# A change to a kernel

A Trainium2 kernel in raw Bass. Each change is traced through the code before it is run; then its result is given, and at the end why.

## The inputs

The reference program's inputs, by name, type and shape:

~~~text
L0_attn_hidden_states: float32 [2, 2048, 256]
L0_attn_Wq: float32 [256, 256]
L0_attn_bq: float32 [256]
L0_attn_Wqa: float32 [256, 16]
L0_attn_bqa: float32 [16]
L0_attn_Wk: float32 [256, 256]
L0_attn_bk: float32 [256]
L0_attn_Wka: float32 [256, 16]
L0_attn_bka: float32 [16]
L0_attn_Wt: float32 [256, 256]
L0_attn_bt: float32 [256]
L0_ffn_norm_weight: float32 [256]
L0_ffn_router_w: float32 [8, 256]
L0_ffn_sw1: float32 [256, 1024]
L0_ffn_sb1: float32 [1024]
L0_ffn_sw2: float32 [1024, 256]
L0_ffn_sb2: float32 [256]
L0_ffn_ew1: float32 [8, 256, 1024]
L0_ffn_eb1: float32 [8, 1024]
L0_ffn_ew2: float32 [8, 1024, 256]
L0_ffn_eb2: float32 [8, 256]
~~~

## The kernel

This version passes the check below. Parts that the changes do not touch are left out, as marked.

~~~python
from contextlib import ExitStack
import numpy as np
import concourse.bass as bass
from concourse import mybir
ALU = mybir.AluOpType
ACT = mybir.ActivationFunctionType
F32 = mybir.dt.float32
F32R = mybir.dt.float32r
BF16 = mybir.dt.bfloat16
I32 = mybir.dt.int32
U32 = mybir.dt.uint32
X = mybir.AxisListType.X
P = 128
D, KD = 256, 2
H, MH = 1024, 8
E = 8
NH = 16
B, S = 2, 2048
T = B * S
NT = T // P
# ... lines 21 to 34 left out
CW = 72
NP = 2 * NT
PAIRS = 8
# ... lines 38 to 65 left out
def build(nc, x, consts, attn, norm, bt, wpack, b1pack, b2pack, out):
    with ExitStack() as ctx:
        def sb(name, shape, dt=F32):
            return ctx.enter_context(nc.sbuf_tensor(name, shape, dt))
        def ps(name, shape):
            return ctx.enter_context(nc.psum_tensor(name, shape, F32))
        def sem(name):
            return ctx.enter_context(nc.semaphore(name))
        zs = nc.dram_tensor("token_in", [T, D], F32).ap()
        ys = nc.dram_tensor("token_out", [2 * T, D], F32).ap()
        x_sb = sb("x_sb", [P, NT, D])
        with ExitStack() as experts:
            w3 = experts.enter_context(nc.sbuf_tensor("w3", [P, 2, W2], F32R))
        with ExitStack() as projection:
            xlow = projection.enter_context(nc.sbuf_tensor("xlow", [P, SH, KD, 512], F32R))
        xT = sb("xT", [P, SH, KD, 512])
        cst = sb("cst", [P, C_ALL])
        nw = sb("nw", [P, KD])
        zscale = sb("zscale", [P, NT])
        dred = sb("dred", [P, B, KD])
        pq = sb("pq", [P, B, KD])
        pk = sb("pk", [P, B, KD])
        small = sb("small", [P, B, 8])
        mrow = sb("mrow", [1, B, 32])
        top = sb("top", [P, 8, NT])
        posm = sb("posm", [P, E, NT])
        sel = posm[:].rearrange("p e t -> p (e t)")[:, 0:P]
        own = posm[:].rearrange("p e t -> p (e t)")[:, P:P + 32]
        dtmp = posm[:].rearrange("p e t -> p (e t)")[:, P + 32:P + 32 + B * KD * NH].rearrange("p (b k h) -> p b k h", b=B, k=KD)
        half = posm[:].rearrange("p e t -> p (e t)")[:, P + 96:P + 104]
        cnt = sb("cnt", [P, 3, E])
        cum = sb("cum", [P, 3, E])
        ends = sb("ends", [P, 3, E])
        offs = sb("offs", [P, 3, E])
        edge = sb("edge", [P, 2, E])
        lift = sb("lift", [P, 2, E])
        half_u, whole_u, over = sb("half_u", [P, E]), sb("whole_u", [P, E]), sb("over", [P, E])
        base = sb("base", [P, 4])
        slots = sb("slots", [P, SLOTS + 2 * NBT + 4 * NCT])
        eid = sb("eid", [P, SLOTS], I32)
        pos = sb("pos", [P, 2, NT], U32)
        dst = sb("dst", [P, CW], U32)
        src = sb("src", [P, CW], U32)
        raw = sb("raw", [P, 2, W2])
        with ExitStack() as routing:
            routing.enter_context(nc.sbuf_tensor("two_slots", [P, 2, 2, W2], F32))
            unit_hot = [routing.enter_context(nc.sbuf_tensor(f"unit_hot{i}", [P, PAIRS, CW], BF16)) for i in range(2)]
            value_hot = [routing.enter_context(nc.sbuf_tensor(f"value_hot{i}", [P, PAIRS, 2, CW], BF16)) for i in range(2)]
# ... lines 114 to 121 stand in the diff
        b2s = sb("b2s", [P, D])
        with ExitStack() as routing:
            lane_hot = routing.enter_context(nc.sbuf_tensor("lane_hot", [P, 2, PAIRS, P], BF16))
        xin = sb("xin", [P, 2, 4, D])
        with ExitStack() as projection:
            projection.enter_context(nc.sbuf_tensor("mixes", [P, B, KD, D], F32))
            mhl = projection.enter_context(nc.sbuf_tensor("mhl", [P, 2, KD, D], F32R))
        fold = sb("fold", [P, 2, B, KD, D])
        gt = fold[:, 0]
        flat = fold[:].rearrange("p a b k d -> p (a b k d)")
        prob = flat[:, 0:B * 512].rearrange("p (b n) -> p b n", b=B)
        route = flat.rearrange("p (r n) -> p r n", r=8)
        pr, pr2, ra, oh1, oh2, oh = (route[:, i, :].rearrange("p (t e) -> p t e", e=E) for i in range(6))
        tot, inc = (route[:, i, :].rearrange("p (e t) -> p e t", e=E) for i in (6, 7))
        thr = route[:, 2, :].rearrange("p (e m) -> p e m", e=E)
        bcmp = flat[:, 0:(SLOTS + NBT + 2 * NCT) * E].rearrange("p (n e) -> p n e", e=E)
        late = flat[:, 4 * NT * E:]
        place = late[:, 0:2 * NP].rearrange("p (s n) -> p s n", s=2)
        part = late[:, 2 * NP:4 * NP].bitcast(U32).rearrange("p (s n) -> p s n", s=2)
        found = late[:, 4 * NP:4 * NP + 3 * CW].rearrange("p (s c) -> p s c", s=3)
        yo = flat[:, 0:4 * D].rearrange("p (r d) -> p r d", r=4)
        with ExitStack() as early:
            z_sb = early.enter_context(nc.sbuf_tensor("z_sb", [P, NT, D], F32))
            att = early.enter_context(nc.sbuf_tensor("att", [P, A_ALL], F32))
            cpair = early.enter_context(nc.sbuf_tensor("cpair", [P, B, D], F32R))
            one2 = early.enter_context(nc.sbuf_tensor("one2", [P, P], F32R))
            stats = early.enter_context(nc.sbuf_tensor("stats", [P, NT, 6], F32))
            ssum, sdif, sm2, mean, var, vare, rstd, nmr = (
                early.enter_context(nc.sbuf_tensor(name, [P, NT], F32))
                for name in ("ssum", "sdif", "sm2", "mean", "var", "vare", "rstd", "nmr"))
            gk = early.enter_context(nc.sbuf_tensor("gk", [P, KD, B, 32], F32))
            pool_sb = early.enter_context(nc.sbuf_tensor("pool_sb", [P, B, KD, NH], F32))
        xhl = sb("xhl", [P, KD, 2, 512], F32R)
        hid = sb("hid", [P, 4, 512])
        hhi = sb("hhi", [P, MH * 512], F32R)
        hlo = sb("hlo", [P, MH * 512], F32R)
        RING = 4
        ring = [xT[:, r].rearrange("p k n -> p (k n)").rearrange("p (k t d) -> p k t d", k=2, t=2) for r in range(RING)]
        psT = ps("psT", [P, 2, 512])
        psU = ps("psU", [P, 4, 512])
        psD = ps("psD", [P, 2, 512])
# ... lines 163 to 172 left out
        wka = att[:, A_WKA:A_WKA + KD * 32].rearrange("p (k n) -> p k n", k=KD)
        rw_in = att[:, A_RW:A_RW + KD * 32]
        rwT = posm[:].rearrange("p e t -> p (e t)")[:, 0:KD * 32].rearrange("p (k n) -> p k n", k=KD)
        hm = cst[:, C_HM:C_HM + KD * NH].rearrange("p (k h) -> p k h", k=KD)
        eye = cst[:, C_EYE:C_EYE + KD * D].rearrange("p (k n) -> p k n", k=KD)
        spare = xin[:].rearrange("p b t n -> p b (t n)")
        eT = spare[:, :, 0:512].rearrange("p b (i g h) -> p b i g h", i=4, g=4)
        pooled = spare[:, :, 512:512 + D]
        bt_bc = spare[:, 0, 768:768 + D]
        bqrep = spare[:, 1, 768:832].rearrange("p (k h) -> p k h", k=KD)
        aq = spare[:, 1, 832:896].rearrange("p (k h) -> p k h", k=KD)
        bk_ = spare[:, 1, 896:1024].rearrange("p (b k h) -> p b k h", b=B, k=KD)
        crow, chi = xin[0:2, 0, 0, 0:D], xin[0:2, 0, 1, 0:D]
        lgT = flat[:, 0:1024].rearrange("p (r n) -> p r n", r=2)
        x_rows = x.rearrange("b (p t) d -> b p t d", p=P)
        out_rows = out.rearrange("b (p t) d -> b p t d", p=P)
        def tiles_of(rows, a, z):
            b = a * B // NT
            return rows[b][:, a - b * NT // B:z - b * NT // B, :]
        zs_rows = zs.rearrange("(n p) d -> p n d", p=P)
        ys_rows = ys.rearrange("(k n p) d -> k p n d", k=2, p=P)
        lanes = cst[:, C_LANE:C_LANE + P].rearrange("p (o j) -> p o j", o=1)
        tiles = cst[:, C_TILE:C_TILE + NP].rearrange("p (n o) -> p n o", o=1)
        C_POOL, C_HEAD = 0, D
        C_FOLD, C_SB, C_SUM, C_MAX = 0, 2 * P, 2 * P, 3 * P
        def wide(ap, n):
            return ap.rearrange("p (o n) -> p o n", o=1).to_broadcast([ap.shape[0], P // n, n])
        first_loaded = [sem(f"first_loaded{n}") for n in range(CH)]
        x_loaded = [sem(f"x_loaded{c}") for c in range(NC)]
        cst_loaded, table_loaded, att_loaded, fold_loaded = sem("cst_loaded"), sem("table_loaded"), sem("att_loaded"), sem("fold_loaded")
        nw_loaded, bt_loaded, rw_ready = sem("nw_loaded"), sem("bt_loaded"), sem("rw_ready")
        raw_loaded = [sem("raw_loaded0"), sem("raw_loaded1")]
        b1_loaded, b2_loaded = [sem("b1_loaded0"), sem("b1_loaded1")], [sem("b2_loaded0"), sem("b2_loaded1")]
        w_hi = [sem("w1_hi"), sem("w2_hi")]
        w_lo = [sem("w1_lo"), sem("w2_lo")]
        xhi_ready, xlo_ready = sem("xhi_ready"), sem("xlo_ready")
        hhi_ready, hlo_ready, rank_read = sem("hhi_ready"), sem("hlo_ready"), sem("rank_read")
        xin_loaded = [sem("xin_loaded0"), sem("xin_loaded1")]
        z_stored = [sem(f"z_stored{i}") for i in range(4)]
        unit_hot_ready, lane_hot_ready, value_hot_ready = sem("unit_hot_ready"), sem("lane_hot_ready"), sem("value_hot_ready")
        found_ps = sem("found_ps")
# ... lines 214 to 220 stand in the diff
        xnT_ps, xnT_ready = sem("xnT_ps"), sem("xnT_ready")
        fold_ps, aq_ready = sem("fold_ps"), sem("aq_ready")
        def by_batch(name):
            return [sem(f"{name}{b}") for b in range(B)]
        score_ps, rowmax_ready, rowmaxT_ps = by_batch("score_ps"), by_batch("rowmax_ready"), by_batch("rowmaxT_ps")
        headmax_ready, max_ps, bias_ready = by_batch("headmax_ready"), by_batch("max_ps"), by_batch("bias_ready")
        prob_ready, probT_ps, probT_ready = by_batch("prob_ready"), by_batch("probT_ps"), by_batch("probT_ready")
        pooled_ps, rsum_ready, pooled_div = by_batch("pooled_ps"), by_batch("rsum_ready"), by_batch("pooled_div")
        pooledT_ps, pooled_sb, headed_ps = by_batch("pooledT_ps"), by_batch("pooled_sb"), by_batch("headed_ps")
        gk_ready, key_ps, key_ready = by_batch("gk_ready"), by_batch("key_ps"), by_batch("key_ready")
        mix_ready, m_ps, m_ready, crow_ready = by_batch("mix_ready"), by_batch("m_ps"), by_batch("m_ready"), by_batch("crow_ready")
        proj_ps, x1_ready = sem("proj_ps"), sem("x1_ready")
        xhigh_ready, xlow_ready = sem("xhigh_ready"), sem("xlow_ready")
        m_low, crow_ps = by_batch("m_low"), by_batch("crow_ps")
        var2_ready, zscale_ready = sem("var2_ready"), sem("zscale_ready")
        z_even, z_odd, zT_ps, zT_ready = sem("z_even"), sem("z_odd"), sem("zT_ps"), sem("zT_ready")
        nmr2_ready = sem("nmr2_ready")
        logits_sb, lgT_ps = sem("logits_sb"), sem("lgT_ps")
        logits_ps, el_ready, onehot_ready = sem("logits_ps"), sem("el_ready"), sem("onehot_ready")
        rank_ps, routed = sem("rank_ps"), sem("routed")
        up_ps, hid_ready, down_done, out_done = sem("up_ps"), sem("hid_ready"), sem("down_done"), sem("out_done")
        blkT_ps = sem("blkT_ps")
        combined_half = sem("combined_half")
        token_rows = [sem(f"token_rows{r}") for r in range(RING)]
        combined, out_stored = sem("combined"), sem("out_stored")
        kinds = "S" * SA + PATTERN + "S" * SZ
        NG = len(kinds)
        nrow = [ROWS[k] for k in kinds]
        steps = [4 if k == "C" else 2 * ROWS[k] for k in kinds]
        G0 = [sum(steps[:g]) for g in range(NG + 1)]
        L0 = [sum(2 * r for r in nrow[:g]) for g in range(NG + 1)]
        lows_before = [L0[g] + max(0, j - 2 if kinds[g] == "C" else j) for g in range(NG) for j in range(steps[g])]
        Q0 = [sum(nrow[:g]) for g in range(NG + 1)]
        use = [min(max(g - SA + 1, 0), SLOTS + 1) for g in range(NG)]
        nth = [kinds[:g].count(kinds[g]) for g in range(NG)]
        late_w1 = [g > 0 and kinds[g - 1] + kinds[g] == "CA" for g in range(NG)]
        slot_of = [nth[g] + {"A": 0, "B": NA, "C": NA + NBT}[kinds[g]] for g in range(SA, SA + SLOTS)]
        unit_of = [{"A": 4 * nth[g], "B": 4 * NA + 2 * nth[g], "C": 4 * NA + 2 * NBT + nth[g]}[kinds[g]]
                   for g in range(SA, SA + SLOTS)]
        high_by_dve = [j < 4 if g == 0 else kinds[g] in "BC" or (g >= SA + SLOTS and j % 4 == 3) for g in range(NG) for j in range(2 * nrow[g])]
        casts = [sum(high_by_dve[:i + 1]) for i in range(L0[NG - 1] + 2 * nrow[-1])]
# ... lines 262 to 267 left out
        def _(sp):
# ... lines 269 to 294 left out
            def down_bias(u, e):
                two = b2pack[e:e + 1, :] if isinstance(e, int) else b2pack[bass.ds(e, 1), :]
                sp.dma_start(b2[:, u % 2, :], two.to_broadcast([P, D])).then_inc(b2_loaded[u % 2], 16)
# ... lines 298 to 307 left out
            def store_rows(n):
                t = 2 * n
                sp.wait_ge(combined, 2 * n + 2)
                if t >= 4 * SA:
                    sp.wait_ge(out_done, Q0[SA + SLOTS] + t - 4 * SA + 2)
# ... lines 313 to 323 left out
            for j in range(SLOTS):
# ... lines 325 to 331 left out
                sp.wait_ge(out_done, Q0[g])
# ... lines 333 to 348 left out
        def _(pool):
# ... lines 350 to 364 left out
            def scatter(j, q):
                n = Q0[SA + j] - Q0[SA] + q
                y = unit_of[j] + q
                pool.wait_ge(out_done, Q0[SA + j] + q + 1)
# ... lines 369 to 385 left out
        def _(pe):
            mm = nc.tensor.matmul
            def busy(bank, n):
                for _ in range(n):
                    mm(bank, ident, cst[:, 0:256], start=True, stop=True)
# ... lines 391 to 403 left out
            def fold_query():
                pe.wait_ge(fold_loaded, 16)
                for k in range(KD):
                    for n in range(KD):
                        mm(psD[:, 0, C_FOLD + k * P:C_FOLD + (k + 1) * P], wqT[:, n, k * P:(k + 1) * P], wide(wqa[:, n, :], 32),
                           start=(n == 0), stop=(n == KD - 1))
                for g in range(4):
                    for n in range(KD):
                        last = mm(psD[32 * g:32 * g + 32, 0, C_SB:C_SB + P], wqa[:, n, :],
                                  att[:, A_BQ + n:A_BQ + n + 1].to_broadcast([P, P]), start=(n == 0), stop=(n == KD - 1))
                last.then_inc(fold_ps, 1)
            def fold_key(b):
                pe.wait_ge(gk_ready[b], 1)
                for k in range(KD):
                    for n in range(KD):
                        mm(psD[:, b, C_FOLD + k * P:C_FOLD + (k + 1) * P], wkT[:, n, k * P:(k + 1) * P], wide(gk[:, n, b, :], 32),
                           start=(n == 0), stop=(n == KD - 1))
                for g in range(4):
                    for n in range(KD):
                        last = mm(psD[32 * g:32 * g + 32, b, C_SB:C_SB + P], gk[:, n, b, :],
                                  att[:, A_BK + n:A_BK + n + 1].to_broadcast([P, P]), start=(n == 0), stop=(n == KD - 1))
                last.then_inc(key_ps[b], 1)
            def score(b, r):
# ... lines 427 to 431 left out
                for k in range(KD):
                    for g in range(4):
                        n = 4 * b + g
                        last = mm(psU[32 * g:32 * g + 32, b, :], aq[:, k, :] if r == 0 else bk_[:, b, k, :],
                                  xT[:, n, k, :], start=(k == 0), stop=(k == KD - 1))
                last.then_inc(score_ps[b], 1)
            def turn_max(b, r):
                pe.wait_ge(rowmax_ready[b], r + 1)
                nc.tensor.transpose(psD[0:1, b, 0:P], small[:, b, 1:2], ident).then_inc(rowmaxT_ps[b], 1)
            def spread_max(b, r):
                pe.wait_ge(headmax_ready[b], r + 1)
                for g in range(4):
                    last = mm(psD[32 * g:32 * g + 32, b, C_MAX:C_MAX + P], mrow[0:1, b, :], ones[0:1, 0:P],
# ... lines 445 to 451 left out
            def pool_rows(b, r):
                pe.wait_ge(probT_ready[b], r + 1)
                for j in range(4):
                    for g in range(4):
                        mm(psD[32 * g:32 * g + 32, b, C_POOL:C_POOL + D], eT[:, b, j, g, :],
                           z_sb[:, b * (S // P) + 4 * g + j, :], start=(j == 0), stop=(j == 3))
                mm(psD[:, b, C_SUM:C_SUM + P], sel, small[:, b, 5:6].to_broadcast([P, P]), start=True, stop=True).then_inc(pooled_ps[b], 1)
            def turn_pooled(b, r):
                pe.wait_ge(pooled_div[b], r + 1)
                for k in range(KD):
                    last = nc.tensor.transpose(psD[:, b, C_POOL + k * P:C_POOL + (k + 1) * P],
                                               pooled[:, b, k * P:(k + 1) * P], ident)
                last.then_inc(pooledT_ps[b], 1)
            def project_pooled(b, r):
# ... lines 466 to 468 left out
                for n in range(KD):
                    for k in range(KD):
                        last = mm(psD[:, b, C_HEAD + n * P:C_HEAD + (n + 1) * P], wmat[:, k, n * P:(n + 1) * P],
                                  wide(pool_sb[:, b, k, :], NH), start=(k == 0), stop=(k == KD - 1))
                last.then_inc(headed_ps[b], 1)
            def mix(b):
                pe.wait_ge(mix_ready[b], 1)
                for k in range(KD):
                    for n in range(KD):
                        last = mm(psU[:, b, k * D:(k + 1) * D], wqT[:, n, k * P:(k + 1) * P], gt[:, b, n, :],
                                  start=(n == 0), stop=(n == KD - 1))
                last.then_inc(m_ps[b], 1)
                for n in range(KD):
                    last = mm(psD[0:32, b, 0:D], bqrep[:, n, :], gt[:, b, n, :], start=(n == 0), stop=(n == KD - 1))
                last.then_inc(crow_ps[b], 1)
            proj_bank = [2 * ((q + 1) % 2) if q < NT // 4 else q % 4 for q in range(NT // 2)]
            def project(q):
# ... lines 486 to 491 left out
                pair = psU[:, proj_bank[q], :].rearrange("p (t n) -> p t n", t=2)
# ... lines 493 to 495 left out
                for tt in range(2):
                    for k in range(KD):
                        mm(pair[:, tt, :], xhigh[b][:, n % 4, k, cols[tt]], mhl[:, 0, k, :], start=(tt == 0 and k == 0), stop=False)
                pe.wait_ge(xlow_ready, n + 1)
                for tt in range(2):
                    for k in range(KD):
                        mm(pair[:, tt, :], xlow[:, n, k, cols[tt]], mhl[:, 0, k, :], start=False, stop=False)
                if q % (NT // 4) == 0:
                    pe.wait_ge(m_low[b], 1)
                for tt in range(2):
                    for k in range(KD):
                        mm(pair[:, tt, :], xhigh[b][:, n % 4, k, cols[tt]], mhl[:, 1, k, :], start=False, stop=False)
                if q % (NT // 4) == 0:
                    pe.wait_ge(crow_ready[b], 1)
                last = mm(pair, one2[:, :], cpair[:, b:b + 1, :].to_broadcast([P, 2, D]), start=False, stop=True)
# ... lines 511 to 521 left out
            def router(b):
                pe.wait_ge(zT_ready, (b + 1) * NT // 4)
                pe.wait_ge(rw_ready, 1)
                for k in range(KD):
                    for g in range(4):
                        n = 4 * b + g
                        last = mm(psD[32 * g:32 * g + 32, b, :], rwT[:, k, :], xT[:, n, k, :],
                                  start=(k == 0), stop=(k == KD - 1))
                last.then_inc(logits_ps, 1)
            def ranks():
                pe.wait_ge(onehot_ready, 1)
                mm(psT[:, 1, 0:NT * E], tri_hot[:, 0, :], ones_hot[:], start=True, stop=True)
                mm(psT[:, 1, NT * E:2 * NT * E], tri_hot[:, 1, :], ones_hot[:], start=True, stop=True).then_inc(rank_ps, 1)
# ... lines 535 to 542 left out
            def find(i):
                pe.wait_ge(lane_hot_ready, i + 1)
                pe.wait_ge(value_hot_ready, i + 1)
                for n in range(PAIRS):
                    last = mm(psT[:, 0, 0:2 * CW], lane_hot[:, i % 2, n, :],
# ... lines 548 to 550 left out
            def up_rows(g):
                slot = 2 * use[g] % 4
                pe.wait_ge(w_lo[0], use[g] + 1)
                pe.wait_ge(xlo_ready, g + 1)
                for j in range(2):
                    n = G0[g] + j
                    pe.wait_ge(hid_ready, n - 3)
                    acc = psU[:, n % 4, :]
                    cols = [slice(k * H + j * 512, k * H + (j + 1) * 512) for k in range(KD)]
                    for k in range(KD):
                        mm(acc, xhl[:, k, 0, 0:P], whi[slot][:, cols[k]], start=(k == 0), stop=False)
                        mm(acc, xhl[:, k, 0, 0:P], wlo[slot][:, cols[k]], start=False, stop=False)
                    for k in range(KD):
                        last = mm(acc, xhl[:, k, 1, 0:P], whi[slot][:, cols[k]], start=False, stop=(k == KD - 1))
                    last.then_inc(up_ps, 1)
            def turn_hidden(g):
                for j in range(2):
                    n = G0[g] + 2 + j
                    pe.wait_ge(hid_ready, n - 1)
                    for i in range(4):
                        last = nc.tensor.transpose(psU[:, n % 4, i * P:(i + 1) * P], hid[:, (n - 2) % 4, i * P:(i + 1) * P], ident)
                    last.then_inc(up_ps, 1)
            def up(g, slot, groups=None):
                pe.wait_ge(xhi_ready, g + 1)
                rows, per = nrow[g] * P, 4 // nrow[g]
                for j in groups or range(2 * nrow[g]):
                    n = G0[g] + j
                    if n >= 4:
                        pe.wait_ge(hid_ready, n - 3)
                    for i in range(per):
                        acc = psU[:, n % 4, i * rows:(i + 1) * rows]
                        cols = [slice(k * H + (j * per + i) * P, k * H + (j * per + i + 1) * P) for k in range(KD)]
                        for k in range(KD):
                            mm(acc, whi[slot][:, cols[k]], xhl[:, k, 0, 0:rows], start=(k == 0), stop=False)
                        for k in range(KD):
                            mm(acc, wlo[slot][:, cols[k]], xhl[:, k, 0, 0:rows], start=False, stop=False)
                        if j == 0 and i == 0:
                            pe.wait_ge(xlo_ready, g + 1)
                        for k in range(KD):
                            last = mm(acc, whi[slot][:, cols[k]], xhl[:, k, 1, 0:rows], start=False, stop=(k == KD - 1))
                    last.then_inc(up_ps, 1)
            def down(g, slot):
                rows = nrow[g] * P
                for q in range(nrow[g]):
# ... lines 595 to 601 stand in the diff
                    def high(c):
                        if q == 0 and c * rows % 512 == 0:
                            j = c * rows // 512
                            if high_by_dve[L0[g] + j]:
                                pe.wait_ge(hhi_ready, casts[L0[g] + j])
# ... lines 607 to 618 stand in the diff
                        high(c)
                    if q == nrow[g] - 1 and kinds[g + 1:g + 2] == "C":
                        turn_hidden(g + 1)
                    for c in range(early):
                        rest(c)
                    for c in range(first, MH):
                        high(c)
                    for c in range(early, MH):
                        last = rest(c)
                    last.then_inc(down_done, 1)
                    if g == 0 and q == 2:
                        ranks()
                    if g == FIND:
                        find(1 + q)
                    if g == FIND + 1 and q < 2:
                        find(6 + q)
            pe.wait_ge(fill_ready, 1)
            for _ in range(18):
                mm(psU[:, 3, 0:256], flat[:, 0:P], flat[:, 0:256], start=True, stop=True)
            pe.wait_ge(cst_loaded, 16)
            for q in range(4):
                turn_rows(q)
            fold_query()
            for q in range(4, 8):
                turn_rows(q)
            score(0, 0)
            busy(psU[:, 3, 0:256], 1)
            turn_max(0, 0)
            turn_rows(8)
            spread_max(0, 0)
            turn_rows(9)
            turn_rows(10)
            turn_probs(0, 0)
            turn_rows(11)
            pool_rows(0, 0)
            busy(psU[:, 3, 0:256], 1)
            turn_pooled(0, 0)
            project_pooled(0, 0)
            turn_rows(12)
            turn_rows(13)
            fold_key(0)
# ... lines 660 to 752 left out
        def _(act):
# ... lines 754 to 769 left out
            def split_hi(h, u, slot):
                act.wait_ge(raw_loaded[h], 16 * (u + 1))
                for half in (slice(0, W2 // 2), slice(W2 // 2, W2)):
                    nc.scalar.activation(whi[slot][:, half], raw[:, h, half], copy).then_inc(w_hi[h], 1)
# ... lines 774 to 781 left out
            def pooled_out(b, r):
                act.wait_ge(rsum_ready[b], r + 1)
                nc.scalar.activation(pooled[:, b, :], psD[:, b, C_POOL:C_POOL + D], copy,
# ... lines 785 to 798 left out
            def logits_out(r):
                act.wait_ge(logits_ps, r + 1)
                nc.scalar.activation(lgT[:, r, :], psD[:, r, :], copy).then_inc(logits_sb, 1)
# ... lines 802 to 865 left out
            def evict(g, j):
# ... lines 867 to 874 left out
                for i in range(per):
                    m = (j - 2 if kinds[g] == "C" else j) * per + i
                    acc = psU[:, n % 4, i * rows:(i + 1) * rows]
                    last = nc.scalar.activation(hid[:, n % 4, i * rows:(i + 1) * rows], acc, ACT.Relu,
                                                bias=b1[:, u % 2, m:m + 1])
                    if rows == 512 and not high_by_dve[L0[g] + j]:
                        last = nc.scalar.activation(hhi[:, j * 512:(j + 1) * 512], acc, ACT.Relu,
# ... lines 882 to 948 left out
        def _(dve):
            count = [0]
            def link(ins):
                count[0] += 1
                ins.then_inc(dve_step, 1)
                dve.wait_ge(dve_step, count[0])
# ... lines 955 to 991 left out
            def folded_query():
                dve.wait_ge(fold_ps, 1)
                V.tensor_copy(aq[:], psD[:, 0, C_FOLD:C_FOLD + KD * P].rearrange("p (k h) -> p k h", k=KD)[:, :, 0:32])
                for b in range(B):
                    last = V.tensor_tensor(small[:, b, 0:1], psD[:, 0, C_SB:C_SB + 1], att[:, A_BQA:A_BQA + 1], ALU.add)
# ... lines 997 to 1007 left out
            def head_max(b, r):
                dve.wait_ge(rowmaxT_ps[b], r + 1)
                V.tensor_reduce(mrow[0:1, b, :], psD[0:1, b, 0:P].rearrange("p (g h) -> p h g", g=4), X,
                                ALU.max).then_inc(headmax_ready[b], 1)
            def softmax_bias(b, r):
# ... lines 1013 to 1017 left out
                link(V.tensor_tensor(small[:, b, 2:3], psD[:, b, C_MAX:C_MAX + 1], small[:, b, 0:1], ALU.add))
                link(V.tensor_tensor(small[:, b, 3:4], small[:, b, 0:1], small[:, b, 2:3], ALU.subtract))
                V.tensor_scalar(small[:, b, 4:5], small[:, b, 3:4], SCALE, None, ALU.mult).then_inc(bias_ready[b], 1)
            def first_lo(h, n):
                half = slice(n * W2 // 2, (n + 1) * W2 // 2)
                dve.wait_ge(w_hi[h], n + 1)
                last = V.tensor_tensor(wlo[h][:, half], raw[:, h, half], whi[h][:, half].bitcast(F32), ALU.subtract)
                if n:
                    last.then_inc(w_lo[h], 1)
            def reciprocal_sum(b, r):
                dve.wait_ge(pooled_ps[b], r + 1)
                V.reciprocal(small[:, b, 6:7], psD[:, b, C_SUM:C_SUM + 1]).then_inc(rsum_ready[b], 1)
            def add_groups(b, r):
                dve.wait_ge(pooledT_ps[b], r + 1)
                V.tensor_reduce(pool_sb[:, b], psD[:, b, C_POOL:C_POOL + D]
                                .rearrange("p (k g h) -> p k h g", k=KD, g=4)[:, :, 0:NH, :], X,
                                ALU.add).then_inc(pooled_sb[b], 1)
            def own_head(b, r):
                dve.wait_ge(headed_ps[b], r + 1)
                link(V.tensor_tensor(dtmp[:, b], psD[:, b, C_HEAD:C_HEAD + KD * P].rearrange("p (n h) -> p n h", n=KD)[:, :, 0:NH],
# ... lines 1038 to 1045 left out
            def folded_key(b):
                dve.wait_ge(key_ps[b], 1)
                V.tensor_copy(bk_[:, b], psD[:, b, C_FOLD:C_FOLD + KD * P].rearrange("p (k h) -> p k h", k=KD)[:, :, 0:32])
                V.tensor_tensor(small[:, b, 0:1], psD[:, b, C_SB:C_SB + 1], att[:, A_BKA:A_BKA + 1],
# ... lines 1050 to 1059 left out
            def bias_row(b):
                dve.wait_ge(crow_ps[b], 1)
                link(V.tensor_tensor(crow, psD[0:2, b, 0:D], bt_bc[0:2, :], ALU.add))
# ... lines 1063 to 1075 left out
            def add_rows(q):
                dve.wait_ge(proj_ps, q + 1)
                pair = x_sb[:, 2 * q:2 * q + 2, :]
                V.tensor_tensor(pair, psU[:, 2 * ((q + 1) % 2) if q < NT // 4 else q % 4, :]
                                .rearrange("p (t n) -> p t n", t=2), pair, ALU.add).then_inc(x1_ready, 1)
# ... lines 1081 to 1188 left out
            add_rows(9)
            first_lo(0, 1)
            add_rows(10)
            add_rows(11)
            second_moments_of(2)
            add_rows(12)
            add_rows(13)
            z_offsets(2)
            turned_lo(0)
            add_rows(14)
            add_rows(15)
            second_moments_of(3)
            last_z_rows()
            def low(g, j):
                n = G0[g] + (j + 2 if kinds[g] == "C" else j)
                part = slice(j * 512, (j + 1) * 512)
                dve.wait_ge(hid_ready, n + 1)
                if high_by_dve[L0[g] + j]:
                    V.tensor_copy(hhi[:, part], hid[:, n % 4, :]).then_inc(hhi_ready, 1)
                    dve.wait_ge(hhi_ready, casts[L0[g] + j])
                    if kinds[g] == "C":
                        dve.wait_ge(down_done, Q0[g])
                V.tensor_tensor(hlo[:, part], hid[:, n % 4, :], hhi[:, part].bitcast(F32),
                                ALU.subtract).then_inc(hlo_ready, 1)
            def lows(g, first, end):
                for j in range(first, end):
                    low(g, j)
            def hidden(g):
                if late_w1[g]:
                    low(g, 0)
                    whole_half(use[g] + 1, 0)
                    lows(g, 1, 3)
                    whole_half(use[g] + 1, 1)
                    lows(g, 3, 8)
                else:
                    lows(g, 0, 2 * nrow[g])
            def whole_half(u, n):
                half = slice(n * W2 // 2, (n + 1) * W2 // 2)
                slot = 2 * u % 4
                dve.wait_ge(raw_loaded[0], 16 * (u + 1))
                V.tensor_copy(whi[slot][:, half], raw[:, 0, half]).then_inc(w_hi[0], 1)
# ... lines 1230 to 1242 stand in the diff
                    dve.wait_ge(b2_loaded[u % 2], 16 * (u // 2 + 1))
# ... lines 1244 to 1252 stand in the diff
                dve.wait_ge(w_hi[h], 2 * u + n + 1)
                last = V.tensor_tensor(wlo[slot][:, half], raw[:, h, half], whi[slot][:, half].bitcast(F32), ALU.subtract)
                if n:
                    last.then_inc(w_lo[h], 1)
            def finish(g):
                u = use[g] + 1
                fresh = g + 1 < NG and use[g + 1] == u
                ahead = fresh and u + 1 <= SLOTS + 1 and not late_w1[g + 1]
                if g + 1 < NG:
                    turned_lo(g + 1)
                if nrow[g] == 4:
                    if g == SA - 1:
                        half_lo(0, u, 0)
                        half_lo(0, u, 1)
                    out_rows_of(g, 0)
                    if fresh:
                        half_lo(1, u, 0)
                    out_rows_of(g, 1)
                    if fresh:
                        half_lo(1, u, 1)
                    out_rows_of(g, 2)
                    if ahead:
                        half_lo(0, u + 1, 0)
                        half_lo(0, u + 1, 1)
                    if kinds[g + 1] != "C":
                        out_rows_of(g, 3)
                    if kinds[g] == "A" and kinds[g + 1] != "C":
                        shared_bias(nth[g])
                else:
                    if kinds[g] == "C":
                        out_rows_of(g - 1, 3)
                    half_lo(1, u, 0)
                    half_lo(1, u, 1)
                    for q in range(nrow[g]):
                        out_rows_of(g, q)
                    if kinds[g] == "C":
                        shared_bias(nth[g - 1])
                    if ahead:
                        half_lo(0, u + 1, 0)
                        half_lo(0, u + 1, 1)
            def shared_bias(i):
                if i == 0:
                    dve.wait_ge(bias_loaded, 16)
                    dve.wait_ge(out_done, 4 * SA)
                for t in range(3 * i, min(NT, 3 * i + 3)):
                    V.tensor_tensor(x_sb[:, t, :], x_sb[:, t, :], b2s[:], ALU.add).then_inc(bias_added, 1)
# ... lines 1299 to 1302 left out
            def best(src, row, onehot):
                link(V.tensor_reduce(top[:, row, :], src[:], X, ALU.min))
                link(V.tensor_tensor(ra[:], src[:], over_e(top[:, row, :]), ALU.is_equal))
                link(V.scalar_tensor_tensor(line(ra), line(ra), -float(E), iota.rearrange("p t e -> p (t e)"),
                                            ALU.mult, ALU.add))
                link(V.tensor_reduce(top[:, row + 1, :], ra[:], X, ALU.min))
                link(V.tensor_scalar(top[:, row + 1, :], top[:, row + 1, :], float(E), None, ALU.add))
                link(V.tensor_tensor(onehot[:], iota, over_e(top[:, row + 1, :]), ALU.is_equal))
# ... lines 1311 to 1325 left out
            link(V.reciprocal(top[:, 0:4:2, :], top[:, 0:4:2, :]))
            link(V.tensor_tensor(top[:, 4, :], top[:, 0, :], top[:, 2, :], ALU.add))
            link(V.tensor_scalar(top[:, 4, :], top[:, 4, :], EPS_W, None, ALU.add))
            link(V.reciprocal(top[:, 5, :], top[:, 4, :]))
            V.tensor_tensor(top[:, 6, :], top[:, 0, :], top[:, 5, :], ALU.mult)
            link(V.tensor_tensor(top[:, 7, :], top[:, 2, :], top[:, 5, :], ALU.mult))
# ... lines 1332 to 1336 left out
                link(V.tensor_tensor_scan(inc[:].rearrange("p e t -> p (e t)"), cst[:, C_SCAN:C_SCAN + E * NT],
                                          tot[:].rearrange("p e t -> p (e t)"), 0.0, ALU.mult, ALU.add))
                link(V.tensor_tensor(tot[:], inc[:], tot[:], ALU.subtract))
                V.tensor_tensor(posm[:], posm[:], tot[:], ALU.add)
                link(V.tensor_tensor(thr[:], inc[:, :, NT - 1:NT].to_broadcast([P, E, MAXU]),
                                     cst[:, C_THR:C_THR + E * MAXU].rearrange("p (e m) -> p e m", e=E), ALU.is_gt))
                V.tensor_reduce(cnt[:, 0, :], thr.rearrange("p e (m r) -> p e m r", r=4)[:, :, :, 3], X, ALU.add)
                V.tensor_reduce(half_u[:], thr.rearrange("p e (m r) -> p e m r", r=2)[:, :, :, 1], X, ALU.add)
                link(V.tensor_reduce(whole_u[:], thr, X, ALU.add))
                V.scalar_tensor_tensor(cnt[:, 1, :], cnt[:, 0, :], -2.0, half_u[:], ALU.mult, ALU.add)
                link(V.scalar_tensor_tensor(cnt[:, 2, :], half_u[:], -2.0, whole_u[:], ALU.mult, ALU.add))
                link(V.tensor_tensor_scan(cum[:].rearrange("p c e -> p (c e)"), cst[:, C_CUM:C_CUM + 3 * E],
                                          cnt[:].rearrange("p c e -> p (c e)"), 0.0, ALU.mult, ALU.add))
            def places():
                link(V.tensor_scalar(ends[:, 0, :], cum[:, 0, :], 4.0 * P, None, ALU.mult))
                link(V.tensor_scalar(base[:, 0:1], ends[:, 0, E - 1:E], float(ROW_B), None, ALU.max))
                link(V.tensor_scalar(ends[:, 1, :], cum[:, 1, :], 2.0 * P, base[:, 0:1], ALU.mult, ALU.add))
                link(V.tensor_scalar(base[:, 1:2], ends[:, 1, E - 1:E], float(ROW_C), None, ALU.max))
                link(V.tensor_scalar(ends[:, 2, :], cum[:, 2, :], float(P), base[:, 1:2], ALU.mult, ALU.add))
                V.tensor_scalar(base[:, 2:3], ends[:, 1, E - 1:E], float(ROW_C - 2 * P), float(ROW_B - 2 * P - ROW_C),
                                ALU.is_gt, ALU.mult)
                V.scalar_tensor_tensor(offs[:, 0, :], cnt[:, 0, :], -4.0 * P, ends[:, 0, :], ALU.mult, ALU.add)
                V.scalar_tensor_tensor(offs[:, 1, :], cnt[:, 1, :], -2.0 * P, ends[:, 1, :], ALU.mult, ALU.add)
                link(V.scalar_tensor_tensor(offs[:, 2, :], cnt[:, 2, :], -float(P), ends[:, 2, :], ALU.mult, ALU.add))
                V.tensor_scalar(over[:], offs[:, 2, :], float(ROW_END), None, ALU.is_ge)
                link(V.tensor_scalar(base[:, 3:4], base[:, 2:3], float(ROW_C - 2 * P - ROW_END), None, ALU.add))
                link(V.scalar_tensor_tensor(offs[:, 2, :], over[:], base[:, 3:4], offs[:, 2, :], ALU.mult, ALU.add))
                link(V.tensor_scalar(edge[:, 0, :], cnt[:, 0, :], 4.0 * P, None, ALU.mult))
                link(V.scalar_tensor_tensor(edge[:, 1, :], cnt[:, 1, :], 2.0 * P, edge[:, 0, :], ALU.mult, ALU.add))
                V.tensor_tensor(lift[:, 0, :], offs[:, 1, :], edge[:, 0, :], ALU.subtract)
                link(V.tensor_tensor(lift[:, 1, :], offs[:, 2, :], edge[:, 1, :], ALU.subtract))
                link(V.tensor_tensor(lift[:, 1, :], lift[:, 1, :], lift[:, 0, :], ALU.subtract))
                link(V.tensor_tensor(lift[:, 0, :], lift[:, 0, :], offs[:, 0, :], ALU.subtract))
            def whole_positions():
                V.tensor_tensor(tot[:], posm[:], per_e(edge[:, 0, :], NT), ALU.is_ge)
                link(V.tensor_tensor(inc[:], posm[:], per_e(edge[:, 1, :], NT), ALU.is_ge))
                V.tensor_tensor(tot[:], tot[:], per_e(lift[:, 0, :], NT), ALU.mult)
                V.tensor_tensor(inc[:], inc[:], per_e(lift[:, 1, :], NT), ALU.mult)
                link(V.tensor_tensor(posm[:], posm[:], per_e(offs[:, 0, :], NT), ALU.add))
                link(V.tensor_tensor(tot[:], tot[:], inc[:], ALU.add))
                link(V.tensor_tensor(posm[:], posm[:], tot[:], ALU.add))
            def own_positions():
# ... lines 1379 to 1385 stand in the diff
                for row, skip in ((0, 0), (1, NA), (2, NA + NBT)):
                    n = SLOTS - skip
                    last = V.tensor_tensor(bcmp[:, first:first + n, :], rho[:, skip:, :],
                                           ends[:, row:row + 1, :].to_broadcast([P, n, E]), ALU.is_ge)
                    first += n
                link(last)
                nB, nC = NBT + NCT, NCT
                four, two, one = slots[:, 0:SLOTS], slots[:, SLOTS:SLOTS + nB], slots[:, SLOTS + nB:SLOTS + nB + nC]
                more, most = slots[:, SLOTS + nB + nC:SLOTS + 2 * nB + nC], slots[:, SLOTS + 2 * nB + nC:SLOTS + 2 * nB + 2 * nC]
                link(V.tensor_reduce(slots[:, 0:first], bcmp, X, ALU.add))
                V.tensor_scalar(more, two, -float(E), None, ALU.add)
                link(V.tensor_scalar(most, one, -float(E), None, ALU.add))
                V.scalar_tensor_tensor(more, four[:, NA:], float(E), more, ALU.is_ge, ALU.mult)
                link(V.scalar_tensor_tensor(most, two[:, NBT:], float(E), most, ALU.is_ge, ALU.mult))
                link(V.tensor_tensor(four[:, NA:], four[:, NA:], more, ALU.add))
                link(V.tensor_tensor(four[:, NA + NBT:], four[:, NA + NBT:], most, ALU.add))
                link(V.tensor_scalar(four, four, float(E - 1), None, ALU.min))
                V.tensor_copy(eid[:], four).then_inc(routed, 1)
            def lane_and_unit():
                whole = pos[:].rearrange("p k t -> p (k t)")
                units, rest = part[:, 0, :], part[:, 1, :]
                V.tensor_scalar(units, whole, 7, None, ALU.logical_shift_right)
                link(V.tensor_scalar(rest, whole, P - 1, None, ALU.bitwise_and))
                V.tensor_copy(place[:, 0, :], units)
                link(V.tensor_copy(place[:, 1, :], rest))
            def hot(i):
                pair = slice(i * PAIRS, (i + 1) * PAIRS)
                unit, lane = (place[:, s, pair].rearrange("p (n o) -> p n o", o=1) for s in range(2))
                if i >= 2:
                    dve.wait_ge(found_ps, i - 1)
                V.tensor_tensor(unit_hot[i % 2][:], lanes[:, :, 0:CW].to_broadcast([P, PAIRS, CW]),
                                unit.to_broadcast([P, PAIRS, CW]), ALU.is_equal).then_inc(unit_hot_ready, 1)
                V.tensor_tensor(lane_hot[:, i % 2], lanes.to_broadcast([P, PAIRS, P]),
                                lane.to_broadcast([P, PAIRS, P]), ALU.is_equal)
                dve.wait_ge(unit_hot_ready, i + 1)
                V.tensor_tensor(value_hot[i % 2][:, :, 1, :], unit_hot[i % 2][:],
                                tiles[:, pair].to_broadcast([P, PAIRS, CW]), ALU.mult).then_inc(lane_hot_ready, 1)
            def rows_of_slots():
                dve.wait_ge(found_ps, NP // PAIRS)
                row, tile = psT[:, 0, 0:CW], psT[:, 0, CW:2 * CW]
                V.tensor_copy(found[:, 0, :], row)
                link(V.tensor_scalar(found[:, 1, :], row, 0.0, float(2 * T + 1), ALU.is_equal, ALU.mult))
# ... lines 1428 to 1468 left out
            def combine(n, summed):
# ... lines 1470 to 1472 left out
                dve.wait_ge(out_done, Q0[SA + SLOTS] + t - 4 * SA if t > max(2 * n, 4 * SA) else 4 * SA)
                for k in range(2):
                    for i in range(2):
# ... lines 1476 to 1478 left out
                        V.scalar_tensor_tensor(x_sb[:, t, :], ring[r][:, k, i, :], top[:, 6 + k, t:t + 1], x_sb[:, t, :],
# ... lines 1480 to 1518 left out
def kernel(**inputs):
# ... lines 1520 to 1533 left out
    w2 = w2.reshape(E + 1, MH, P, D).transpose(0, 2, 1, 3).reshape(E + 1, P, W2)
    arrays = {
# ... lines 1536 to 1541 left out
        "b1pack": np.concatenate([a[F + "eb1"], a[F + "sb1"][None]]).reshape(E + 1, MH, P).transpose(0, 2, 1),
# ... lines 1543 to 1553 left out
~~~

## The check

Each version is built for the chip and then run in the instruction-level simulator with its race detector on. The run must end, and the outputs must be finite and agree with the reference within bounds. A version can fail by a data race, a semaphore race, a deadlock, NaN or inf, wrong values, a read of memory that it has not written, or a refusal by the build. The simulator fills memory that was never written with NaN and refuses most reads of bytes that still belong to an earlier tile.

## Change 1, to the kernel above

~~~diff
--- before.py
+++ after.py
@@ -114,8 +114,7 @@
             ones_hot = routing.enter_context(nc.sbuf_tensor("ones_hot", [P, NT * E], BF16))
             tri_hot = routing.enter_context(nc.sbuf_tensor("tri_hot", [P, 2, P], BF16))
         w = sb("w", [P, 3, 2, W2], F32R)
-        wpair = [w[:, 0], w[:, 1], w[:, 2], w3]
-        whi, wlo = ([pair[:, i, :] for pair in wpair] for i in range(2))
+        whi, wlo = ([pair[:, i, :] for pair in (w[:, 0], w[:, 1], w[:, 2], w3)] for i in range(2))
         xhigh = [w[:, 1 + b].rearrange("p s (i k n) -> p (s i) k n", k=KD, n=512) for b in range(B)]
         b1 = sb("b1", [P, 2, MH])
         b2 = sb("b2", [P, 2, D])
@@ -214,7 +213,7 @@
         y_stored = [sem(f"y_stored{r}") for r in range(4)]
         idx_ready = sem("idx_ready")
         bias_loaded = sem("bias_loaded")
-        half_added, bias_added = sem("half_added"), sem("bias_added")
+        bias_added = sem("bias_added")
         dve_step, pool_step = sem("dve_step"), sem("pool_step")
         var_ready, rstd_ready, fill_ready = sem("var_ready"), sem("rstd_ready"), sem("fill_ready")
         nmr_ready, xn_even, xn_odd = sem("nmr_ready"), sem("xn_even"), sem("xn_odd")
@@ -595,7 +594,7 @@
                     n = Q0[g] + q
                     if n >= 2:
                         pe.wait_ge(out_done, n - 1)
-                    acc = psD[:, n % 2, :].rearrange("p (s n) -> p s n", s=2)
+                    acc = psD[:, n % 2, 0:D]
                     late = kinds[g] == "S" and g > SA and q == 0
                     if q == nrow[g] - 1 and kinds[g + 1:g + 2] == "C":
                         up_rows(g + 1)
@@ -607,12 +606,13 @@
                             else:
                                 pe.wait_ge(hid_ready, G0[g] + j + 1)
                         part = slice(c * rows + q * P, c * rows + (q + 1) * P)
-                        mm(acc, hhi[:, part], wpair[slot][:, :, c * D:(c + 1) * D], start=(c == 0), stop=False)
+                        mm(acc, hhi[:, part], whi[slot][:, c * D:(c + 1) * D], start=(c == 0), stop=False)
+                        mm(acc, hhi[:, part], wlo[slot][:, c * D:(c + 1) * D], start=False, stop=False)
                     def rest(c):
                         if q == 0 and c * rows % 512 == 0:
                             pe.wait_ge(hlo_ready, L0[g] + c * rows // 512 + 1)
                         part = slice(c * rows + q * P, c * rows + (q + 1) * P)
-                        return mm(acc[:, 1, :], hlo[:, part], whi[slot][:, c * D:(c + 1) * D], start=False, stop=(c == MH - 1))
+                        return mm(acc, hlo[:, part], whi[slot][:, c * D:(c + 1) * D], start=False, stop=(c == MH - 1))
                     first = MH - 1 if late else 4 if kinds[g] == "C" else MH
                     early = MH - 2 if late else 4 if kinds[g] == "C" else 0
                     for c in range(first):
@@ -1230,13 +1230,12 @@
                 half_lo(0, u, n)
             def out_rows_of(g, q):
                 n, u = Q0[g] + q, use[g]
-                acc = psD[:, n % 2, :].rearrange("p (s n) -> p s n", s=2)
                 if kinds[g] == "S":
                     row = x_sb[:, 4 * nth[g] + q, :]
                     if g > SA:
                         dve.wait_ge(bias_added, NT)
                     dve.wait_ge(down_done, n + 1)
-                    V.tensor_tensor(row, acc[:, 0, :], row, ALU.add).then_inc(half_added, 1)
+                    V.tensor_tensor(row, psD[:, n % 2, 0:D], row, ALU.add).then_inc(out_done, 1)
                 else:
                     y = n - Q0[SA]
                     row = yo[:, y % 4, :]
@@ -1244,9 +1243,7 @@
                     dve.wait_ge(down_done, n + 1)
                     if y >= 4:
                         dve.wait_ge(y_stored[y % 4], 16 * (y // 4))
-                    V.tensor_tensor(row, acc[:, 0, :], b2[:, u % 2, :], ALU.add).then_inc(half_added, 1)
-                dve.wait_ge(half_added, n + 1)
-                V.tensor_tensor(row, acc[:, 1, :], row, ALU.add).then_inc(out_done, 1)
+                    V.tensor_tensor(row, psD[:, n % 2, 0:D], b2[:, u % 2, :], ALU.add).then_inc(out_done, 1)
             def half_lo(h, u, n):
                 half = slice(n * W2 // 2, (n + 1) * W2 // 2)
                 slot = (2 * u + h) % 4
@@ -1379,7 +1376,7 @@
                 for k, (onehot, prod) in enumerate(((oh1, ra), (oh2, pr2))):
                     link(V.tensor_tensor(prod[:], onehot[:], posm[:].rearrange("p e t -> p t e"), ALU.mult))
                     link(V.tensor_reduce(top[:, 4 + k, :], prod[:], X, ALU.add))
-                    V.tensor_copy(pos[:, k, :], top[:, 4 + k, :])
+                    link(V.tensor_copy(pos[:, k, :], top[:, 4 + k, :]))
             def experts_of_slots():
                 rho = cst[:, C_RHO:C_RHO + SLOTS * E].rearrange("p (n e) -> p n e", e=E)
                 first = 0
~~~

### Trace

1. The diff, hunk by hunk.
 - Hunk 1: the list `wpair` goes; `whi` and `wlo` are built from the same four pairs. SBUF tensors `w` and `w3`, no size change.
 - Hunk 2: semaphore `half_added` goes; `bias_added` stays.
 - Hunk 3: in `down`, `acc` becomes `psD[:, n % 2, 0:D]`, 256 columns of a bank instead of two halves of 256.
 - Hunk 4: `high(c)` issues two matmuls into `acc`, with `whi` and then `wlo`; `rest(c)` writes `acc` instead of `acc[:, 1, :]`.
 - Hunks 5 and 6: `out_rows_of` does one add per row and puts `out_done` on it; the wait on `half_added` and the second add go.
 - Hunk 7: the copy into `pos[:, k, :]` in `own_positions` is linked on `dve_step`.

2. Hunk 1, names. `whi[i] = pair[:, 0, :]` and `wlo[i] = pair[:, 1, :]` for pairs `w[:,0]`, `w[:,1]`, `w[:,2]`, `w3`. Slot 3 is still the separate tensor `w3`, `[P, 2, W2]` in F32R. The order of the list is kept, so the slots that `half_lo`, `split_hi` and `whole_half` write (`(2*u + h) % 4`, `2*u % 4`) are the same storage. Does a printed line still use `wpair`? Its only printed reader is the old `high`, which the diff replaces. A use in a left-out line would stop the build, but no printed line shows one.

3. Hunk 4, shapes. `hhi[:, part]` is 128 columns from `c*rows + q*P`. The moving operand `whi[slot][:, c*D:(c+1)*D]` is `[P, 256]` F32R in SBUF, and so is the `wlo` one. The output is `[128, 256]` fp32, 1024 bytes at the start of a 2 KiB bank. It is one bank, within 512 columns, with both inputs of one dtype. With c = 7 the slice is 1792:2048, and W2 = MH*D = 2048 from `reshape(E + 1, P, W2)`. All in range.

4. Hunk 4, accumulation flags. An ordinary row (first = 8, early = 0) issues, for c = 0, `whi` with start=True, then `wlo` with start=False. The Trainium skill's PSUM page says the first clears the written bits of the bank on the quadrants it touches and sets them for its columns; a matmul without the flag adds where the bit is set. So the `wlo` product lands on the `whi` product, column for column. c = 3 adds two more products, c = 7 the last two; then `rest(0)` to `rest(7)` add `hlo @ whi`, the last with stop=True.
   A late row has first = 7, early = 6: highs 0 to 6, rests 0 to 5, high 7, rests 6 and 7. Only c = 0 starts and only rest 7 stops.
   The row before a C unit's first high runs after `up_rows(g + 1)`, which writes psU. `turn_hidden` also writes psU. A C unit has first = 4, early = 4: highs 0 to 3, rests 0 to 3, highs 4 to 7, rests 4 to 7. No second start falls in the open psD group.
   The three groups of products that used to be split over two halves and added by the DVE are now summed in PSUM. The sum is the same: hh·wh + hh·wl + hl·wh. Only fp32 rounding order differs, and `up` accumulates exactly these three kinds of product in one region.

5. Weight readiness. Is `wlo` read earlier than before? The old moving operand `wpair[slot][:, :, c*D:(c+1)*D]` covered rows 0 and 1 of the pair, so it read the low part at the same point in `high(c)`. The new reads are the same bytes at the same place in PE order, and no PE wait is removed. The line that waits on `w_lo[1]` is left out, but the bytes it must guard are unchanged.

6. Release of `hhi`, `hlo` and the weights. `last = rest(c)` ends at c = 7 and `last.then_inc(down_done, 1)` follows. The tensor-engine page states that matmuls complete in program order, so the added `wlo` matmuls finish before that increment. `low` waits on `down_done` before a C unit's `hlo` write, and that count is still one per row.

7. PSUM bank reuse. n = 0 writes bank 0 and n = 1 bank 1 without an `out_done` wait, as before, and now in half the columns. n = 2 waits `out_done >= 1`, which means row 0's add is complete. A middle row n = 20 (bank 0) waits 19, so row 18 has been read. The last row waits for the row two before it in the same way. `out_done` now sits on the sole reader of the bank; previously it sat on the second of two readers. So no read of bank n % 2 can meet the next PE writes, and a DVE read of one bank beside PE writes to the other touches different banks.
   Earlier tenants of psD such as `router` and `logits_out` face a write to a subset of the former columns at the same place.

8. Hunks 5 and 6, the semaphores. `half_added` had one waiter, `dve.wait_ge(half_added, n + 1)`, and two incrementers; all go together. `out_done` gains one increment per call in both branches: the old single increment after the if/else becomes one in each arm. After row n the count is n + 1, which is what `scatter` (`Q0[SA + j] + q + 1`), `store_rows`, `combine` and `shared_bias` (`4 * SA`) expect. No double count and no missing count.

9. The output values. S row: `x_sb row = psD + x_sb row`, once. Expert row: `yo = psD + b2[:, u % 2, :]`. The old second add supplied the low products, which are now in psD already. Each instruction has one PSUM input and one SBUF input, which the PSUM page allows for VectorE.

10. Did the removed wait order anything else? It guarded the read-after-write on `row` between the two adds; that pair is gone. The vector page warns that same-engine read-after-write needs a semaphore, so each neighbour needs a look.
   - `shared_bias` on rows written by the leading S units: at i = 0 it waits `out_done >= 4 * SA`, all those adds complete.
   - S rows after the experts read what `shared_bias` wrote: `dve.wait_ge(bias_added, NT)` precedes them.
   - `yo[:, y % 4, :]` rewritten at y = 4: waits `y_stored[0] >= 16`, and the store was issued behind `out_done`.
   - `b2` buffer reuse: the loader loop waits `sp.wait_ge(out_done, Q0[g])`, and the reader of `b2` now carries `out_done` itself.
   - `half_lo` writes `wlo` from `raw` and `whi` after its own `w_hi` wait; it shares nothing with `row`.
   - `combine` touches `x_sb` rows and waits `out_done` for summed rows. For rows it combines before their shared sum, the later S add reads the combined row; the call order and the end of `combine` are left out. The printed lines show no pair there that only `half_added` ordered.

11. Hunk 7. `link` counts in Python, so two more links raise both increments and expected values by two: the wait follows its own increment and is met when the copy completes. The copy precedes `lane_and_unit`, which reads `pos`, so the order is only tightened. Nothing else printed waits on `dve_step`, so no fixed count is displaced, and the DVE's wait cannot form a cycle with another engine.

12. Weighing. The riskiest new access is the `wlo` matmul accumulating onto the `whi` product in `psD[:, n % 2, 0:D]`, released to the DVE and back. It closes by `start=(c == 0)` on the first matmul only, by `down_done` on the last, and by `pe.wait_ge(out_done, n - 1)` against the single reader. What remains is the unseen end of `combine`, where a removed wait might have helped incidentally. The forecast is that the version passes.

Verdict before the run: it passes the check (chance of passing: 90 in 100).

### Result

The version passed the check. It also gave the right result on a Trainium2 chip.

## Why change 1 passed

A near version failed with a data race:

~~~text
RaceCondition: Single-core race (core 0)
READ(pos) without proper synchronization with prior op WRITE(pos) which is DVE instruction #368, but this READ is only synchronized with DVE instructions through #367.
Prior Instruction I-9603 : DVE TensorCopy wait:S[dve_step]>=124 out=[dt.uint32@pos_set+32:[[64, 128], [1, 32]]] in=[dt.float32@top_set+160:[[256, 128], [1, 32]]] 
[cut]
~~~

From that version to this one:

~~~diff
--- before.py
+++ after.py
@@ -1377,5 +1377,5 @@
                     link(V.tensor_tensor(prod[:], onehot[:], posm[:].rearrange("p e t -> p t e"), ALU.mult))
                     link(V.tensor_reduce(top[:, 4 + k, :], prod[:], X, ALU.add))
-                    V.tensor_copy(pos[:, k, :], top[:, 4 + k, :])
+                    link(V.tensor_copy(pos[:, k, :], top[:, 4 + k, :]))
             def experts_of_slots():
                 rho = cst[:, C_RHO:C_RHO + SLOTS * E].rearrange("p (n e) -> p n e", e=E)
~~~

The weakest place is the last copy in `own_positions`. `V.tensor_copy(pos[:, k, :], top[:, 4 + k, :])` writes `pos`, and `lane_and_unit` reads it as `whole` on the same engine. For k=0 the copy is followed by the linked instructions of k=1, whose waits on later `dve_step` increments cover it. For k=1 nothing linked follows inside the function.

The near version left that copy bare. The message names a write of `pos_set+32` with 32 elements, which is the k=1 half (instruction #368), and says the read is synchronized only through #367. The reader is cut off; it is likely the shift or the mask in `lane_and_unit`. The changed `link(...)` puts an increment on the copy and makes the DVE wait for it before any later DVE instruction issues.

The bare copy also stands in the original kernel, which passed. There a row add probably fell between copy and read, and `dve.wait_ge(half_added, n + 1)` waited on a DVE instruction later than the copy. This change removes that wait. The calls are left out, so this is likely, not shown.

The rule comes from the message, and the Trainium skill's Vector engine page agrees: program order alone does not make a same-engine read-after-write safe. The near version on a chip: not run.

The PSUM side holds through `start=(c == 0)`, `down_done` and `pe.wait_ge(out_done, n - 1)`.

The trace in hindsight. Steps 4, 7 and 8 decided it: one start per group, one reader per bank, one `out_done` per row. Step 11 found the added link harmless ("the order is only tightened") but missed that it is needed.

Step 10 asked what else the removed wait ordered and never listed `pos`; step 12 placed the remaining doubt in "the unseen end of `combine`", where the near run points to `pos`.

Step 2 is false: "Its only printed reader is the old `high`". The old `whi, wlo` line, `for pair in wpair`, read it too; the change rewrites both.

Steps 2, 5 and 10 leaned on left-out lines. The pass settles the doubt over `wpair` in the build, and in the simulator those over the `w_lo[1]` wait and `combine`.

To carry over. When a change removes a same-engine semaphore wait, check every earlier unlinked write on that engine whose later reader may have been covered by it, not only the pair it was written for. A `link` added in the same change may be its replacement.
